# A change to a kernel

A Trainium2 kernel in raw Bass. Each change is traced through the code before it is run; then its result is given, and at the end why.

## The inputs

From the reference program:

~~~python
kernel_name = 'mk_perceiver_d2_seqx_r4_3369b1'
~~~

The reference program's inputs, by name, type and shape:

~~~text
x: float32 [2, 256, 256]
ctx_768: float32 [2, 4096, 192]
L0_xattn_Wq: float32 [256, 1024]
L0_xattn_Wk: float32 [192, 1024]
L0_xattn_Wv: float32 [192, 1024]
L0_xattn_Wo: float32 [1024, 256]
L0_xattn_bo: float32 [256]
L0_xattn_q_down: float32 [256, 32]
L0_xattn_q_up: float32 [32, 1024]
L0_xattn_q_alpha: float32 [1]
L0_xattn_k_down: float32 [192, 32]
L0_xattn_k_up: float32 [32, 1024]
L0_xattn_k_alpha: float32 [1]
L0_xattn_v_down: float32 [192, 32]
L0_xattn_v_up: float32 [32, 1024]
L0_xattn_v_alpha: float32 [1]
L0_xattn_o_down: float32 [1024, 32]
L0_xattn_o_up: float32 [32, 256]
L0_xattn_o_alpha: float32 [1]
L0_xattn_Wk_ipa: float32 [192, 1024]
L0_xattn_Wv_ipa: float32 [192, 1024]
L0_attn_W_in: float32 [1288, 256]
L0_attn_b_in: float32 [1288]
L0_attn_conv_w: float32 [768, 4]
L0_attn_conv_b: float32 [768]
L0_attn_dt_bias: float32 [8]
L0_attn_A_log: float32 [8]
L0_attn_D: float32 [8]
L0_attn_norm_w: float32 [512]
L0_attn_W_out: float32 [256, 512]
L0_attn_b_out: float32 [256]
L0_ffn_gate_w: float32 [8, 256]
L0_ffn_w_gate: float32 [8, 128, 256]
L0_ffn_w_up: float32 [8, 128, 256]
L0_ffn_w_down: float32 [8, 256, 128]
L1_xattn_Wq: float32 [256, 256]
L1_xattn_bq: float32 [256]
L1_xattn_Wk: float32 [192, 256]
L1_xattn_bk: float32 [256]
L1_xattn_Wv: float32 [192, 256]
L1_xattn_bv: float32 [256]
L1_xattn_Wo: float32 [256, 256]
L1_xattn_bo: float32 [256]
L1_xattn_ln_gamma: float32 [256]
L1_xattn_ln_beta: float32 [256]
L1_attn_w_q: float32 [256, 256]
L1_attn_w_k: float32 [256, 256]
L1_attn_w_v: float32 [256, 256]
L1_attn_w_o: float32 [256, 256]
L1_ffn_gate_w: float32 [8, 256]
L1_ffn_beta: float32 [8]
L1_ffn_gate_proj_w: float32 [8, 256, 512]
L1_ffn_up_proj_w: float32 [8, 256, 512]
L1_ffn_down_proj_w: float32 [8, 512, 256]
L1_ffn_shared_gate_w: float32 [1, 256, 512]
L1_ffn_shared_up_w: float32 [1, 256, 512]
L1_ffn_shared_down_w: float32 [1, 512, 256]
~~~

## The kernel

This version passes the check below. Parts that the changes do not touch are left out, as marked.

~~~python
from contextlib import ExitStack
import numpy as np
import concourse.bass as bass
from concourse import mybir
from concourse.alu_op_type import AluOpType as ALU
F32 = mybir.dt.float32
F32R = mybir.dt.float32r
U32 = mybir.dt.uint32
ACT = mybir.ActivationFunctionType
AX = mybir.AxisListType.X
P = 128
B = 2
L = 256
D = 256
T = B * L
TT = T // P
# ... lines 17 to 23 left out
class Core:
    def __init__(self, nc, ctx, args):
# ... lines 26 to 28 left out
        self.ident = self.sbuf(ctx, "ident", [P, P])
        self.ones = self.sbuf(ctx, "ones", [P, P])
        self.psum = ctx.enter_context(nc.psum_tensor("psum_banks", [P, 8, BANK], F32))
    def sbuf(self, ctx, name, shape, dtype=F32, side=None):
        return ctx.enter_context(self.nc.sbuf_tensor(self.unused(name), shape, dtype, side=side or "left"))
    def sem(self, ctx, name, lasting=False):
        semaphore = (self.program if lasting else ctx).enter_context(self.nc.semaphore(self.unused(name)))
        if not lasting:
            assert semaphore.num not in self.counted, "a semaphore that hasn't been cleared since its last use"
            self.counted.add(semaphore.num)
        return semaphore
    def clear_semaphores(self):
# ... lines 41 to 43 left out
        with self.nc.Block() as block:
            @block.gpsimd
            def _(pool):
                for first, last in zip(firsts, lasts):
# ... lines 48 to 54 left out
def setup(core, meanwhile):
    nc = core.nc
    with ExitStack() as ctx:
        x_in = core.sem(ctx, "x_in")
        zeroed = core.sem(ctx, "zeroed")
        with nc.Block() as block:
# ... lines 61 to 67 left out
            def _(pool):
                pool.memset(core.ident[:, :], 0.0).then_inc(zeroed, 1)
                pool.memset(core.ones[:, :], 1.0)
                pool.wait_ge(zeroed, 1)
                pool.affine_select(out=core.ident[:, :], in_=core.ident[:, :], compare_op=ALU.not_equal, fill=1.0,
                                   base=0, pattern=[[-1, P]], channel_multiplier=1)
def layernorm_transposed(core, xnT, tag, meanwhile=None):
    nc, psum = core.nc, core.psum
    with ExitStack() as ctx:
# ... lines 77 to 88 left out
        with nc.Block() as block:
# ... lines 90 to 116 left out
            def _(pe):
                for t in range(TT):
                    pe.wait_ge(xn_ready, t + 1)
                    for c in range(DC):
                        last = pe.transpose(psum[:, c, t * P:(t + 1) * P], xn[:, t, c * P:(c + 1) * P],
                                            core.ident[:, :])
# ... lines 123 to 159 left out
def l0_weights(core, w_parts, s, wk, wv, parts_stored):
    nc, psum = core.nc, core.psum
    wq, raw, up, down, alpha = s.wq, s.raw, s.up, s.down, s.alpha
    with ExitStack() as ctx:
# ... lines 164 to 173 left out
        with nc.Block() as block:
# ... lines 175 to 180 left out
            def _(pe):
                for semaphore, count in s.loads:
                    pe.wait_ge(semaphore, count)
                for i in range(6):
                    last = pe.transpose(psum[0:RANK, i // 4, i % 4 * P:(i % 4 + 1) * P], down[:, i, :], core.ident[:, :])
# ... lines 186 to 224 left out
def l0_queries(core, wq, xnT, qT, last, tokens):
    nc, psum = core.nc, core.psum
    with ExitStack() as ctx:
        q_done = core.sem(ctx, "q_done")
        q_kept = core.sem(ctx, "q_kept")
        with nc.Block() as block:
            @block.sync
            def _(sp):
                for dst, src in last.pairs:
                    sp.dma_start(dst, src).then_inc(last.arrived, 16)
                for step in range(tokens.SLOTS):
                    tokens.start(sp, step)
# ... lines 237 to 272 left out
def l0_last_weights_and_context(core, last, qT, p_ipaT, parts_stored, first_w, tokens, started, cA_hi, cA_lo, cB):
    nc, psum = core.nc, core.psum
    HK = H0 * IPA
    G, SLOTS, STEPS_C = tokens.G, tokens.SLOTS, tokens.STEPS
    tok, wA, wB = last.tok, last.wA, last.wB
    with ExitStack() as ctx:
# ... lines 279 to 284 left out
        top = core.sbuf(ctx, "s_ipa_max", [P, TT * H0])
# ... lines 286 to 303 left out
        with nc.Block() as block:
            @block.sync
            def _(sp):
# ... lines 307 to 310 left out
                for i in range(started, STEPS_C):
                    if i >= SLOTS:
                        sp.wait_ge(turned, i - SLOTS + 1)
                    tokens.start(sp, i)
# ... lines 315 to 318 left out
            def _(pe):
                def turn(i):
                    pe.wait_ge(tokens.arrived[i % SLOTS], 32 * (i // SLOTS + 1))
# ... lines 322 to 324 left out
                    turn_tokens(pe, core, 2 * (i % 2), tokens.tok[:, i % SLOTS, :, :]).then_inc(turned, 1)
                pe.wait_ge(last.arrived, 16 * len(last.pairs))
                pe.transpose(psum[:, 4, 0:B * IPA], tok[:, 0:P], core.ident[0:B * IPA, 0:B * IPA])
                pe.transpose(psum[0:CB, 4, B * IPA:2 * B * IPA], tok[:, P:CD],
                             core.ident[0:B * IPA, 0:B * IPA]).then_inc(tok_turned, 1)
                turn(0)
# ... lines 331 to 337 left out
                turn(1)
                pe.wait_ge(k_ready, 4)
                for b in range(B):
# ... lines 341 to 344 left out
                    turn(2 + b)
                for t in range(TT):
                    pe.wait_ge(sT_kept, t // 2 + 1)
                    done = pe.transpose(psum[:, 4, t * HK:(t + 1) * HK], sT[:, t * P:(t + 1) * P], core.ident[0:HK, 0:HK])
                done.then_inc(s_done, 1)
                for i in range(4, STEPS_C - 1):
                    turn(i)
                pe.wait_ge(soft, 5)
                for t in range(TT):
                    done = pe.transpose(psum[0:HK, 5, t * P:(t + 1) * P],
                                        e[:, t * H0:(t + 1) * H0, :].rearrange("p h k -> p (h k)"), core.ident[:, :])
                done.then_inc(p_turned, 1)
                turn(STEPS_C - 1)
            @block.vector
            def _(dve):
# ... lines 360 to 389 left out
                dve.tensor_reduce(top[:, :], sp, AX, ALU.max).then_inc(soft, 1)
                dve.wait_ge(soft, 1)
                dve.tensor_tensor(s[:, :, :], sp, top[:, :, None].to_broadcast([P, TT * H0, IPA]),
# ... lines 393 to 444 left out
def turn_tokens(pe, core, bank, tok):
    for g in range(4):
        for w in range(2):
            last = pe.transpose(core.psum[:, bank + w, g * P:(g + 1) * P], tok[:, g, w * P:(w + 1) * P], core.ident[:, :])
# ... lines 449 to 454 left out
        self.core, self.b = core, b
# ... lines 456 to 458 left out
        rows = slice(step * self.G * P, (step + 1) * self.G * P)
# ... lines 460 to 462 left out
FIRST_STEP = -1
LAST_STEP = UNITS * STEPS
# ... lines 465 to 478 left out
def steps_of_pieces():
    first, second, top, behind = ({g: [] for g in range(FIRST_STEP, LAST_STEP)} for _ in range(4))
    for m in range(1, UNITS):
        for c in range(CHUNKS):
            if (m, c) != (1, 0):
                second[key_step(m, c)].append(("keys", m, c))
            for i in range(2):
                top[max_step(m, c, i)].append(("max", m, c, i))
# ... lines 487 to 493 left out
    return first, second, top, behind
# ... lines 495 to 500 left out
def l0_attention(core, keep, late, first_w, cA_hi, cA_lo, cB, qT, p_ipaT):
# ... lines 502 to 507 left out
    first, second, top, behind = steps_of_pieces()
    in_bank0 = [("keys", 1, 0)] + [p for g in range(FIRST_STEP, LAST_STEP) for p in first[g] + second[g] + behind[g]]
    before_in_bank0 = dict(zip(in_bank0, [("keys", 0, CHUNKS - 2)] + in_bank0))
    wide = nc.dram_tensor("ctx_second_wide", (N, 2 * P), F32, kind="Internal").ap()
    with ExitStack() as ctx:
# ... lines 513 to 518 left out
        neg_max = core.sbuf(ctx, "neg_max", [P, 4])
# ... lines 520 to 525 left out
        sem = lambda n: core.sem(ctx, n)
# ... lines 527 to 570 left out
        with nc.Block() as block:
# ... lines 572 to 669 left out
            def _(dve):
# ... lines 671 to 705 left out
                def maxima(m):
                    dve.wait_ge(m_read, (m + 1) * CHUNKS * 2)
                    dve.tensor_reduce(neg_max[:, :], part_max[:, :, :, :].rearrange("p h t c -> p (h t) c"), AX,
# ... lines 709 to 768 left out
                for g in range(FIRST_STEP, LAST_STEP):
# ... lines 770 to 774 left out
                    for piece in top[g][:1] + second[g] + top[g][1:] if maximum_first(g) else second[g] + top[g]:
# ... lines 776 to 797 left out
            def _(pe):
# ... lines 799 to 806 left out
                def prepare(piece, alone=False):
# ... lines 808 to 849 left out
                    if kind in ("turn_a", "turn_b"):
                        c, part = piece[2], cA_lo if kind == "turn_a" else cB
                        pe.wait_ge(tok_in[c % 4], (c // 4 + 1) * 32)
                        for g in range(CHUNK // P):
                            tile = slice(c * CHUNK + g * P, c * CHUNK + (g + 1) * P)
                            last = pe.transpose(psum[:, bank, g * P:(g + 1) * P], part[:, tile].bitcast(F32), core.ident[:, :])
                        last.then_inc(turned, 1)
                def spread_maxima(m):
                    pe.wait_ge(max_ready, m + 1)
                    for i in range(2):
                        for h in range(2):
                            at = 2 * h + i
                            last = pe.matmul(psum[rows(h), 1, i * P:(i + 1) * P], neg_max[:, at:at + 1].to_broadcast([P, HD0]),
                                             core.ident[:, :], start=True, stop=True, tile_position=(0, HD0 * h))
# ... lines 864 to 918 left out
                def output_part(step):
                    ident = core.ident
                    if 1 <= step <= 8:
                        pe.wait_ge(o_kept, step)
                    if step in (0, 1):
                        if step == 0:
                            pe.wait_ge(wo_in, 16 * len(o.wo_pairs))
                        for i in range(4):
                            last = pe.transpose(psum[0:RANK, 0, i * P:(i + 1) * P], o.down[:, 4 * step + i, :], ident[:, :])
# ... lines 928 to 933 left out
                    if step == 6:
                        pe.wait_ge(ipa_in, 16 * len(o.ipa_pairs))
                        pe.transpose(psum[:, 0, 0:B * IPA], o.tok[:, 0:P], ident[0:B * IPA, 0:B * IPA])
                        pe.transpose(psum[0:CB, 0, B * IPA:2 * B * IPA], o.tok[:, P:CD],
                                     ident[0:B * IPA, 0:B * IPA]).then_inc(o_turned, 1)
# ... lines 939 to 972 left out
                for g in range(FIRST_STEP, LAST_STEP):
# ... lines 974 to 988 left out
                    for piece in top[g][:1]:
# ... lines 990 to 992 left out
                    for piece in top[g][1:]:
# ... lines 994 to 1002 left out
def l0_cross_attention(core, keep):
# ... lines 1004 to 1006 left out
    with ExitStack() as attention, ExitStack() as late:
# ... lines 1008 to 1011 left out
        with ExitStack() as early:
# ... lines 1013 to 1017 left out
            tokens = ContextLoads(core, early, 0)
# ... lines 1019 to 1022 left out
            l0_queries(core, w_qkv.wq, xnT, qT, last, tokens)
            l0_last_weights_and_context(core, last, qT, p_ipaT, parts_stored, first_w, tokens, tokens.SLOTS, cA_hi, cA_lo, cB)
# ... lines 1025 to 1034 left out
def turned_weights(core, items, tag, loads):
    nc, psum = core.nc, core.psum
    with ExitStack() as ctx:
        turned = core.sem(ctx, tag + "_w_turned")
        kept = [core.sem(ctx, f"{tag}_w_kept{i}") for i in range(2)]
        with nc.Block() as block:
            @block.tensor
            def _(pe):
                for semaphore, count in loads:
                    pe.wait_ge(semaphore, count)
                for i, (src, dst) in enumerate(items):
# ... lines 1046 to 1048 left out
                    pe.transpose(psum[0:cols, i % 8, 0:rows], src, core.ident[0:rows, 0:rows]).then_inc(turned, 1)
            @block.scalar
            def _(act):
                for i, (src, dst) in enumerate(items):
# ... lines 1053 to 1057 left out
            def _(dve):
                for i, (src, dst) in enumerate(items):
# ... lines 1060 to 1063 left out
def start_loads(core, ctx, pairs, tag):
# ... lines 1065 to 1078 left out
    return [(semaphore, 16 * len(lot)) for semaphore, lot in zip(arrived, lots)]
# ... lines 1080 to 1173 left out
def ssm_scan(core, s):
    nc, psum = core.nc, core.psum
    UNITS = B * SH
    with ExitStack() as ctx:
# ... lines 1178 to 1197 left out
        with nc.Block() as block:
# ... lines 1199 to 1213 left out
            def _(pe):
# ... lines 1215 to 1220 left out
                for t in range(TT):
                    if t >= 2:
                        pe.wait_ge(x_ready, t - 1)
                    for c in range(XT):
                        last = pe.transpose(psum[:, 2 + t % 2, c * P:(c + 1) * P], s.xbc[:, c, t * P:(t + 1) * P],
                                            core.ident[:, :])
# ... lines 1227 to 1387 left out
def l0_state_space(core, s):
    with ExitStack() as ctx:
# ... lines 1390 to 1398 left out
        items = [(s.w_in[:, t, c * P:(c + 1) * P], s.w_inT[:, c, t * P:(t + 1) * P])
                 for t in range(full) for c in range(DC)]
        items += [(s.w_in[0:SH, full, c * P:(c + 1) * P], s.w_inT[:, c, full * P:DPROJ]) for c in range(DC)]
        items += [(s.w_out[:, r, c * P:(c + 1) * P], s.w_outT[:, c, r * P:(r + 1) * P])
                  for r in range(DC) for c in range(XT)]
        turned_weights(core, items, "ssm", s.loads)
# ... lines 1405 to 1409 left out
def route(core, xnT, gate_w, beta, top, weight, tag):
    nc, psum = core.nc, core.psum
    with ExitStack() as ctx:
# ... lines 1413 to 1420 left out
        index_f = core.sbuf(ctx, tag + "_index_f", [P, TT, top])
        e = core.sbuf(ctx, tag + "_exp_logit", [P, TT, EX])
        sigmoid = core.sbuf(ctx, tag + "_sigmoid", [P, TT, EX])
        chosen = core.sbuf(ctx, tag + "_chosen", [P, top, TT, EX])
# ... lines 1425 to 1436 left out
        with nc.Block() as block:
# ... lines 1438 to 1447 left out
            def _(pe):
                pe.wait_ge(gate_in, loads)
                for c in range(DC):
                    last = pe.transpose(psum[:, 0, c * EX:(c + 1) * EX], gate[:, c * P:(c + 1) * P],
                                        core.ident[0:EX, 0:EX])
# ... lines 1453 to 1464 left out
            def _(dve):
# ... lines 1466 to 1488 left out
                dve.tensor_copy(index_f[:, :, :], index[:, :, 0:top]).then_inc(index_ready, 1)
# ... lines 1490 to 1494 left out
                for k in range(top):
                    for t in range(TT):
                        out = weight[:, t, :] if top == 1 else chosen[:, k, t, :]
                        dve.scalar_tensor_tensor(out, number[:, :], index_f[:, t, k:k + 1], sigmoid[:, t, :],
                                                 ALU.is_equal, ALU.mult).then_inc(picked, 1)
                if top == 2:
                    dve.wait_ge(picked, top * TT)
# ... lines 1502 to 1512 left out
def l0_mixture(core, s):
    nc, psum, a = core.nc, core.psum, core.args
    with ExitStack() as ctx:
# ... lines 1516 to 1519 left out
        items = []
        for e in range(EX):
            items += [(s.raw[:, k, e, c * P:(c + 1) * P], gate_upT[:, e, k, c, :]) for k in range(2) for c in range(DC)]
            items += [(s.raw_down[:, e, c, :], downT[:, e, c * P:(c + 1) * P]) for c in range(DC)]
        turned_weights(core, items, "moe0", s.loads)
        layernorm_transposed(core, xnT, "moe0")
        route(core, xnT, a["L0_ffn_gate_w"], None, 1, weight, "moe0")
        with ExitStack() as late:
# ... lines 1528 to 1540 left out
            with nc.Block() as block:
                @block.tensor
                def _(pe):
                    for t in range(TT):
                        last = pe.transpose(psum[0:EX, 0, t * P:(t + 1) * P], weight[:, t, :], core.ident[:, :])
                    last.then_inc(turned, 1)
                    pe.wait_ge(weightT_ready, 1)
                    def spread_weight(e):
                        if e >= 1:
                            pe.wait_ge(xs_ready, e)
                        pe.matmul(psum[:, 1, :], core.ident[0:EX, e:e + 1].to_broadcast([EX, P]), weightT[:, :],
# ... lines 1552 to 1614 left out
def fetch_expert(s, engine, slot, sources, at):
    for dst, src, k in zip((s.w_gu[:, slot, 0], s.w_gu[:, slot, 1], s.wd[:, slot]), sources, (DC, DC, MT)):
# ... lines 1617 to 1777 left out
H1, HD1 = 16, 16
GROUP = 4
GROUPS = H1 // GROUP
GD = GROUP * HD1
VW = HD1 + 1
HEAD_PAIRS = H1 // 2
SCALE1 = HD1 ** -0.5
NORM_EPS = 1e-12
def l1x_queries(core, s):
    nc, psum = core.nc, core.psum
    with ExitStack() as ctx:
# ... lines 1789 to 1795 left out
        q_hi = core.sbuf(ctx, "q1_normed_hi", [P, TT, H1, HD1], F32R)
        qn = core.sbuf(ctx, "q1_parts", [P, TT, H1, 4, HD1])
# ... lines 1798 to 1806 left out
        with nc.Block() as block:
            @block.tensor
            def _(pe):
# ... lines 1810 to 1814 left out
                for t in range(TT):
                    pe.wait_ge(qn_ready, 2 * t + 2)
                    for pair in range(HEAD_PAIRS):
                        last = pe.transpose(psum[:, pair, t * P:(t + 1) * P],
                                            qn[:, t, 2 * pair:2 * pair + 2, :, :].rearrange("p h a d -> p (h a d)"),
                                            core.ident[:, :])
# ... lines 1821 to 1825 left out
            def _(dve):
# ... lines 1827 to 1836 left out
                for t in range(TT):
                    dve.tensor_scalar(q_hi[:, t, :, :], s.Qp[:, t, :].rearrange("p (h d) -> p h d", d=HD1),
                                      norm[:, t:t + 1], None, ALU.mult).then_inc(q_hi_ready, 1)
                for t in range(TT):
                    dve.wait_ge(q_hi_ready, t + 1)
                    dve.tensor_copy(qn[:, t, :, 0:2, :],
                                    q_hi[:, t, :, None, :].bitcast(F32).to_broadcast([P, H1, 2, HD1])).then_inc(qn_ready, 1)
                    dve.scalar_tensor_tensor(qn[:, t, :, 2, :], s.Qp[:, t, :].rearrange("p (h d) -> p h d", d=HD1),
# ... lines 1845 to 1847 left out
                for pair in range(0, HEAD_PAIRS, 2):
                    dve.tensor_copy(s.q_parts[:, pair, :], psum[:, pair, :])
            @block.scalar
            def _(act):
# ... lines 1852 to 1857 left out
                for pair in range(1, HEAD_PAIRS, 2):
# ... lines 1859 to 1890 left out
def l1x_keys_values(core, b, s, keys, values, inv_norm, k_ready):
    nc, psum = core.nc, core.psum
    G = 4
    with ExitStack() as ctx:
# ... lines 1895 to 1900 left out
        sem = lambda n: core.sem(ctx, n)
# ... lines 1902 to 1915 left out
        with nc.Block() as block:
            @block.gpsimd
            def _(pool):
                pool.memset(values[:, :, :, :, HD1], 1.0)
# ... lines 1920 to 1938 left out
            def _(pe):
                passes = ((0, cA_hi), (1, cA_hi), (0, cA_lo), (2, cB), (3, cB))
                def turn(c, slot, i):
# ... lines 1942 to 1972 left out
                def chunk(c, slot, after, first=False):
                    project_keys(c, slot)
                    if after:
                        turn(c + 1, *after)
# ... lines 1977 to 1980 left out
                turn(0, 0, 0)
# ... lines 1982 to 1990 left out
            def _(act):
# ... lines 1992 to 1997 left out
                def keys_hi(c, d):
                    act.wait_ge(k_done, c * 2 + d + 1)
                    for half in range(2):
                        rows = slice(GD * half, GD * (half + 1))
# ... lines 2002 to 2023 left out
            def _(dve):
# ... lines 2025 to 2034 left out
                def keys_lo(c, d):
                    for half in range(2):
                        rows, other = slice(GD * half, GD * (half + 1)), slice(GD * (1 - half), GD * (2 - half))
# ... lines 2038 to 2042 left out
                def keep_values(c):
                    for half in range(2):
                        dve.wait_ge(v_done, c * 2 + half + 1)
                        for j in range(2):
                            last = dve.tensor_tensor(
                                values[:, :, bass.ds(c * G + 2 * half + j, 1), :, 0:HD1].rearrange("p g a h d -> p (g a) h d"),
                                psum[:, 4 + half, j * D:(j + 1) * D].rearrange("p (g h d) -> p g h d", h=GROUP, d=HD1),
                                s.bv[:, :].rearrange("p (g h d) -> p g h d", h=GROUP, d=HD1), ALU.add)
# ... lines 2051 to 2077 left out
def load_key_pairs(sp, s, keys, g, half, k_ready):
    cols = slice(half * HT * P, (half + 1) * HT * P)
    for r in range(GROUP):
        hi, lo = GD * (g % 2) + HD1 * r, GD * (1 - g % 2) + HD1 * r
        for i, row in enumerate((hi, lo, hi)):
            to = GD * (r % 2) + HD1 * i
            sp.dma_start(s.k_pairs[to:to + HD1, half, r // 2, :].bitcast(F32),
                         keys[row:row + HD1, g, cols].bitcast(F32)).then_inc(k_ready[half], 16)
def l1x_attention(core, b, s, keys, inv_norm, k_ready):
# ... lines 2087 to 2089 left out
    with ExitStack() as ctx:
        probs = core.sbuf(ctx, "probs1", [P, 4, GROUP, L])
        sem = lambda n: core.sem(ctx, n)
# ... lines 2093 to 2096 left out
        with nc.Block() as block:
# ... lines 2098 to 2118 left out
            def _(pe):
                def scores(step):
# ... lines 2121 to 2126 left out
                    for pair in range(2):
                        for h in range(2):
                            rows = slice(GD * h, GD * (h + 1))
# ... lines 2130 to 2150 left out
def l1x_output(core, s):
    nc, psum = core.nc, core.psum
    with ExitStack() as ctx:
        inv = core.sbuf(ctx, "o1_inv", [P, TT, H1])
# ... lines 2155 to 2162 left out
        sem = lambda n: core.sem(ctx, n)
# ... lines 2164 to 2166 left out
        with nc.Block() as block:
# ... lines 2168 to 2175 left out
            def _(pe):
                for t in range(TT):
                    for g in range(GROUPS):
                        last = pe.transpose(psum[:, t, g * P:(g + 1) * P], s.o_raw[:, g, t * P:(t + 1) * P], core.ident[:, :])
                    last.then_inc(turned, 1)
                for t in range(TT):
                    pe.wait_ge(o_ready, t + 1)
                    for c in range(DC):
                        last = pe.transpose(psum[:, 4 + c, t * P:(t + 1) * P], o[:, t, c * P:(c + 1) * P], core.ident[:, :])
# ... lines 2185 to 2191 left out
            def _(dve):
                for t in range(TT):
                    dve.wait_ge(turned, t + 1)
                    got = psum[:, t, :].rearrange("p (h w) -> p h w", w=32)
                    dve.reciprocal(inv[:, t, :], got[:, :, HD1]).then_inc(o_step, 1)
                    dve.wait_ge(o_step, t + 1)
                    dve.tensor_tensor(o[:, t, :].rearrange("p (h d) -> p h d", d=HD1), got[:, :, 0:HD1],
                                      inv[:, t, :, None].to_broadcast([P, H1, HD1]), ALU.mult).then_inc(o_ready, 1)
# ... lines 2200 to 2230 left out
def l1_cross_attention(core, ctx):
    s = Tiles()
    s.Qp = core.sbuf(ctx, "Qp", [P, TT, D])
    s.q_parts = core.sbuf(ctx, "q1_parts_turned", [P, HEAD_PAIRS, T], F32R)
# ... lines 2235 to 2261 left out
def fetch_l1_self_attention(core, ctx):
    a, s = core.args, Tiles()
    s.cos = core.sbuf(ctx, "rope_cos_t", [P, 2, HD1])
    s.sin = core.sbuf(ctx, "rope_sin_t", [P, 2, HD1])
# ... lines 2266 to 2272 left out
def l1_self_attention(core, s):
    nc, psum = core.nc, core.psum
    with ExitStack() as ctx:
# ... lines 2276 to 2279 left out
        items = []
        for i in range(4):
            for r in range(DC):
                for c in range(DC):
                    dst = woT[:, c, r * P:(r + 1) * P] if i == 3 else qkvT[:, c, i * D + r * P:i * D + (r + 1) * P]
                    items.append((s.raw[:, i, r, c * P:(c + 1) * P], dst))
        turned_weights(core, items, "self", s.loads)
        layernorm_transposed(core, xnT, "self")
        v_flat = core.sbuf(ctx, "v_self", [P, TT * H1 * VW + 16])
        v = v_flat[:, 0:TT * H1 * VW].rearrange("p (t h d) -> p t h d", t=TT, h=H1)
        turned_parts = core.sbuf(ctx, "qk_self_parts_turned", [P, 2, HEAD_PAIRS, T], F32R)
        with ExitStack() as mid:
            qk = core.sbuf(mid, "qk_rotated", [P, TT, 2 * D])
            qk_sin = core.sbuf(mid, "qk_sin", [P, TT, 2 * D])
            qk_hi = core.sbuf(mid, "qk_self_hi", [P, TT, 2 * H1, HD1], F32R)
            parts = core.sbuf(mid, "qk_self_parts", [P, TT, 2, H1, 4, HD1])
# ... lines 2296 to 2299 left out
            rounds = [(side, first) for first in (0, HEAD_PAIRS // 2) for side in range(2)]
            def turned_bank(r, i):
                return 4 * (1 - r % 2) + i
            def turned_to(r, i):
                side, first = rounds[r]
                return turned_parts[:, side, first + i, :]
            with nc.Block() as block:
                @block.gpsimd
                def _(pool):
                    pool.memset(parts[:, :, 0, :, 3, :], 0.0)
                    pool.memset(parts[:, :, 1, :, 3, 1:HD1], 0.0)
                    pool.memset(parts[:, :, 1, :, 3, 0:1], 1.0).then_inc(padded, 1)
                    pool.memset(v[:, :, :, HD1], 1.0)
                    pool.memset(v_flat[:, TT * H1 * VW:], 0.0)
# ... lines 2314 to 2317 left out
                def _(pe):
                    for t in range(TT):
                        if t >= 2:
                            pe.wait_ge(rotated, 3 * (t - 1))
                            pe.wait_ge(v_kept, t - 1)
                        for c in range(DC):
                            last = pe.matmul(psum[:, t % 2, :], xnT[:, c, t * P:(t + 1) * P], qkvT[:, c, 0:2 * D], start=c == 0, stop=c == DC - 1)
                        last.then_inc(qk_done, 1)
                        for c in range(DC):
                            last = pe.matmul(psum[:, 2 + t % 2, 0:D], xnT[:, c, t * P:(t + 1) * P], qkvT[:, c, 2 * D:3 * D], start=c == 0, stop=c == DC - 1)
                        last.then_inc(v_done, 1)
                    pe.wait_ge(padded, 1)
                    for r, (side, first) in enumerate(rounds):
                        if r == 1:
                            pe.wait_ge(rotated, 3 * TT)
                            pe.wait_ge(v_kept, TT)
                        if r >= 2:
                            pe.wait_ge(kept[0], 2 * (r - 1))
                            pe.wait_ge(kept[1], 2 * (r - 1))
                        for t in range(TT):
                            if r == 0:
                                pe.wait_ge(hi_spread, 2 * (t + 1))
                                pe.wait_ge(lo_ready, 2 * (t + 1))
                            for i in range(HEAD_PAIRS // 2):
                                last = pe.transpose(psum[:, turned_bank(r, i), t * P:(t + 1) * P],
                                                    parts[:, t, side, 2 * (first + i):2 * (first + i) + 2, :, :].rearrange("p h a d -> p (h a d)"),
                                                    core.ident[:, :])
                        last.then_inc(turned, 1)
                @block.scalar
                def _(act):
                    def spread_hi(t):
                        act.wait_ge(hi_ready, t + 1)
                        act.activation(parts[:, t, 0, :, 0:2, :], qk_hi[:, t, 0:H1, None, :].bitcast(F32).to_broadcast([P, H1, 2, HD1]),
                                       ACT.Copy).then_inc(hi_spread, 1)
                        k_slots = parts[:, t, 1, :, :, :].rearrange("p h (s two) d -> p h s two d", two=2)[:, :, :, 0, :]
                        act.activation(k_slots, qk_hi[:, t, H1:2 * H1, None, :].bitcast(F32).to_broadcast([P, H1, 2, HD1]),
                                       ACT.Copy).then_inc(hi_spread, 1)
                    for t in range(TT):
                        act.wait_ge(v_done, t + 1)
                        act.activation(v[:, t, :, 0:HD1], psum[:, 2 + t % 2, 0:D].rearrange("p (h d) -> p h d", d=HD1),
                                       ACT.Copy).then_inc(v_kept, 1)
                        if t >= 1:
                            spread_hi(t - 1)
                    spread_hi(TT - 1)
                    for r in range(len(rounds)):
                        act.wait_ge(turned, r + 1)
                        for i in range(2):
                            act.activation(turned_to(r, i), psum[:, turned_bank(r, i), :], ACT.Copy).then_inc(kept[0], 1)
                @block.vector
                def _(dve):
                    def rotate(t):
                        dve.wait_ge(qk_done, t + 1)
                        got = psum[:, t % 2, :].rearrange("p (h d) -> p h d", d=HD1)
                        pairs = psum[:, t % 2, :].rearrange("p (h d two) -> p h d two", d=HD1 // 2, two=2)
                        out = qk_sin[:, t, :].rearrange("p (h d two) -> p h d two", d=HD1 // 2, two=2)
                        signed = sin[:, t % 2, :].rearrange("p (d two) -> p d two", two=2)
                        dve.tensor_tensor(qk[:, t, :].rearrange("p (h d) -> p h d", d=HD1), got,
                                          cos[:, t % 2, None, :].to_broadcast([P, 2 * H1, HD1]), ALU.mult).then_inc(rotated, 1)
                        for part in range(2):
                            dve.tensor_tensor(out[:, :, :, part], pairs[:, :, :, 1 - part],
                                              signed[:, None, :, part].to_broadcast([P, 2 * H1, HD1 // 2]),
                                              ALU.mult).then_inc(rotated, 1)
                    def split(t):
                        whole = qk[:, t, :].rearrange("p (h d) -> p h d", d=HD1)
                        dve.wait_ge(summed, t + 1)
                        dve.tensor_copy(qk_hi[:, t, :, :], whole).then_inc(hi_ready, 1)
                        dve.wait_ge(hi_ready, t + 1)
                        for side, slot in ((0, 2), (1, 1)):
                            heads = slice(side * H1, (side + 1) * H1)
                            dve.tensor_tensor(parts[:, t, side, :, slot, :], whole[:, heads, :], qk_hi[:, t, heads, :].bitcast(F32),
                                              ALU.subtract).then_inc(lo_ready, 1)
                    for t in range(TT):
                        rotate(t)
                        if t >= 1:
                            split(t - 1)
                    split(TT - 1)
                    for r in range(len(rounds)):
                        dve.wait_ge(turned, r + 1)
                        for i in range(2, 4):
                            dve.tensor_copy(turned_to(r, i), psum[:, turned_bank(r, i), :]).then_inc(kept[1], 1)
# ... lines 2398 to 2410 stand in the diff
        o = core.sbuf(ctx, "self_o", [P, TT, D])
        oT = core.sbuf(ctx, "self_oT", [P, DC, T])
        sem = lambda n: core.sem(ctx, n)
# ... lines 2414 to 2420 stand in the diff
            return 2 + 2 * (i % SLOTS)
        with nc.Block() as block:
            @block.sync
            def _(sp):
# ... lines 2425 to 2435 stand in the diff
                    item, bank = items[i], bank_of(i)
                    if i >= SLOTS:
                        other = items[i - SLOTS]
                        pe.wait_ge(ready[other[0]], count[other])
                    if item[0] == "turn":
                        b = item[1]
# ... lines 2442 to 2453 stand in the diff
                            for h in range(2):
                                rows = slice(GD * h, GD * (h + 1))
                                last = pe.matmul(psum[:, bank + h, pair * L:(pair + 1) * L], turned_parts[rows, still, 2 * g + pair, tile],
                                                 turned_parts[rows, moving, 2 * g + pair, whole], start=True, stop=True)
                    last.then_inc(s_done, 1)
                def weigh(item):
                    _, b, g, k = item
                    n = count[item] - 1
                    group = b * GROUPS + g
                    pe.wait_ge(p_ready, n + 1)
                    if k == 0 and group >= 2:
                        pe.wait_ge(kept, group - 1)
                    for r in range(GROUP):
                        at = ((b * QT + k) * H1 + g * GROUP + r) * VW
                        last = pe.matmul(psum[32 * r:32 * r + 32, group % 2, 0:L], v_flat[:, at:at + 32],
                                         probs[:, n % 4, r % 2 * 2 + r // 2, :], start=k == 0, stop=k == QT - 1,
                                         tile_position=(0, 32 * r))
                    last.then_inc(pv_done, 1)
                scores(0)
                scores(1)
                for i, item in enumerate(items):
                    if i + 2 < len(items):
                        scores(i + 2)
                    if item[0] == "exp":
                        weigh(item)
                pe.wait_ge(kept, B * GROUPS)
                for t in range(TT):
                    for g in range(GROUPS):
                        last = pe.transpose(psum[:, t, g * P:(g + 1) * P], o_raw[:, g, t * P:(t + 1) * P], core.ident[:, :])
                    last.then_inc(back, 1)
                for t in range(TT):
                    pe.wait_ge(o_ready, t + 1)
                    for c in range(DC):
                        last = pe.transpose(psum[:, 6 + c, t * P:(t + 1) * P], o[:, t, c * P:(c + 1) * P], core.ident[:, :])
                last.then_inc(o_turned, 1)
                pe.wait_ge(oT_ready, DC)
                for t in range(TT):
                    for c in range(DC):
                        last = pe.matmul(psum[:, t, 0:D], oT[:, c, t * P:(t + 1) * P], woT[:, c, :], start=c == 0, stop=c == DC - 1)
                    last.then_inc(y_done, 1)
            @block.scalar
            def _(act):
                for i, item in enumerate(items):
                    bank = bank_of(i)
                    if item[0] == "exp":
                        n = count[item] - 1
                        act.wait_ge(s_done, i + 1)
                        if n >= 4:
                            act.wait_ge(pv_done, n - 3)
                        act.activation(probs[:, n % 4, :, :], psum[:, bank:bank + 2, :].rearrange("p t (a q) -> p (t a) q", q=L),
                                       ACT.Exp, scale=SCALE1).then_inc(p_ready, 1)
                    if item[0] == "turn":
                        b = item[1]
                        act.wait_ge(s_done, i + 1)
                        act.activation(neg_turned[:, b * L:(b + 1) * L], psum[0:H1, bank, 0:L], ACT.Copy).then_inc(neg_ready, 1)
            @block.vector
            def _(dve):
                def keep(item):
                    _, b, g, k = item
                    if k == QT - 1:
                        dve.wait_ge(pv_done, count[item])
                        dve.tensor_copy(o_raw[:, g, b * L:(b + 1) * L], psum[:, (b * GROUPS + g) % 2, 0:L]).then_inc(kept, 1)
                for i, item in enumerate(items):
                    bank = bank_of(i)
# ... lines 2518 to 2524 stand in the diff
                        keep(items[i - 3])
                for item in items[-3:]:
                    keep(item)
                for t in range(TT):
                    dve.wait_ge(back, t + 1)
                    got = psum[:, t, :].rearrange("p (h w) -> p h w", w=32)
                    dve.reciprocal(inv[:, t, :], got[:, :, HD1]).then_inc(inv_ready, 1)
                    dve.wait_ge(inv_ready, t + 1)
                    dve.tensor_tensor(o[:, t, :].rearrange("p (h d) -> p h d", d=HD1), got[:, :, 0:HD1],
                                      inv[:, t, :, None].to_broadcast([P, H1, HD1]), ALU.mult).then_inc(o_ready, 1)
                dve.wait_ge(o_turned, 1)
                for c in range(DC):
                    dve.tensor_copy(oT[:, c, :], psum[:, 6 + c, :]).then_inc(oT_ready, 1)
                for t in range(TT):
                    dve.wait_ge(y_done, t + 1)
                    dve.tensor_tensor(core.x[:, t, :], core.x[:, t, :], psum[:, t, 0:D], ALU.add)
def store(core, out):
    nc = core.nc
    with ExitStack() as ctx:
        stored = core.sem(ctx, "stored")
        with nc.Block() as block:
            @block.sync
            def _(sp):
                sp.dma_start(out.rearrange("b (t p) d -> p (b t) d", p=P), core.x[:, :, :]).then_inc(stored, 16)
                sp.wait_ge(stored, 16)
def perceiver(nc, args, out):
    with ExitStack() as ctx:
        core = Core(nc, ctx, args)
        with ExitStack() as layer:
            w_state_space, w_mixture = l0_cross_attention(core, layer)
            core.clear_semaphores()
            l0_state_space(core, w_state_space)
            core.clear_semaphores()
            l0_mixture(core, w_mixture)
            core.clear_semaphores()
        with ExitStack() as layer:
            w_self, w_mixture = l1_cross_attention(core, layer)
            core.clear_semaphores()
            l1_self_attention(core, w_self)
            core.clear_semaphores()
            l1_mixture(core, w_mixture)
        store(core, out)
def rope_tables():
    rates = np.power(10000.0, np.arange(8) / 8.0).astype(np.float32)
    angle = (np.arange(L, dtype=np.float32)[:, None] * rates[None, :]).astype(np.float64)
    cos, sin = np.cos(angle).astype(np.float32), np.sin(angle).astype(np.float32)
    return np.repeat(cos, 2, 1), np.stack([-sin, sin], -1).reshape(L, 16)
def kernel(**inputs):
    import concourse.bacc as bacc
    from concourse.bass_utils import run_bass_kernel_spmd
    nc = bacc.Bacc("TRN2", target_bir_lowering=False, num_devices=1)
    cos, sin = rope_tables()
    arrays, args = {}, {}
    for name, value in {**inputs, "rope_cos": cos, "rope_sin": sin}.items():
        value = np.ascontiguousarray(value)
        arrays["in_" + name] = value
        args[name] = nc.dram_tensor("in_" + name, value.shape, mybir.dt.from_np(value.dtype), kind="ExternalInput").ap()
    out = nc.dram_tensor("out", (B, L, D), F32, kind="ExternalOutput").ap()
    perceiver(nc, args, out)
    result = run_bass_kernel_spmd(nc, [arrays], core_ids=[0])
    return result.results[0]["out"]
~~~

## The check

Each version is built for the chip and then run in the instruction-level simulator with its race detector on. The run must end, and the outputs must be finite and agree with the reference within bounds. A version can fail by a data race, a semaphore race, a deadlock, NaN or inf, wrong values, a read of memory that it has not written, or a refusal by the build. The simulator fills memory that was never written with NaN and refuses most reads of bytes that still belong to an earlier tile. The race detector takes semaphore waits and drains, with what follows from them, as order. Queue order serves between TensorE's matmuls and transposes, except in the row-tile case below; on another engine it does not order a compute instruction's write after an earlier compute instruction's read, whatever the distance. It also counts as data races, when nothing orders them, two engines on one PSUM bank and 32-partition quadrant, reads included; two matmuls from different row tiles of one tiling mode into one bank and quadrant; and two Pool instructions in which different Q7 cores both read or both write the same 16 partitions, the cores being counted from each operand's start partition. A wait on an engine's compute instruction covers its earlier compute instructions. Most reads of SBUF or PSUM bytes last written under another tensor's name are refused, padding included.

## Change 1, to the kernel above

~~~diff
--- before.py
+++ after.py
@@ -2398,13 +2398,10 @@
         QT = L // P
         tops = [[("top", b, t, g) for t in range(QT) for g in range(GROUPS)] for b in range(B)]
         exps = [[("exp", b, g, k) for g in range(GROUPS) for k in range(QT)] for b in range(B)]
-        items = tops[0] + [("turn", 0)] + tops[1][:3]
-        for e, top in zip(exps[0], tops[1][3:]):
-            items += [e, top]
-        items += [("turn", 1)] + exps[0][len(tops[1]) - 3:] + exps[1]
+        items = tops[0] + [("turn", 0)] + tops[1] + [("turn", 1)] + exps[0] + exps[1]
         count = {item: sum(other[0] == item[0] for other in items[:i + 1]) for i, item in enumerate(items)}
         probs = core.sbuf(ctx, "self_probs", [P, 4, GROUP, L])
-        neg_max = core.sbuf(ctx, "self_neg_max", [P, TT, 2, HEAD_PAIRS])
+        neg_max = core.sbuf(ctx, "self_neg_max", [P, TT, HEAD_PAIRS, 2])
         neg_turned = core.sbuf(ctx, "self_neg_max_turned", [H1, T], F32R)
         o_raw = core.sbuf(ctx, "self_o_raw", [P, GROUPS, T])
         inv = core.sbuf(ctx, "self_inv", [P, TT, H1])
@@ -2414,7 +2411,7 @@
         s_done, max_ready, neg_ready, p_ready, pv_done, kept, inv_ready, o_ready, back, o_turned, oT_ready, y_done = (
             sem("self_" + n) for n in ("scores_done", "max_ready", "neg_ready", "probs_ready", "pv_done", "o_kept",
                                        "inv_ready", "o_ready", "o_back", "o_turned", "oT_ready", "y_done"))
-        neg_in = sem("self_neg_max_in")
+        neg_in = [sem(f"self_neg_max_in_b{b}") for b in range(B)]
         ready = {"top": max_ready, "turn": neg_ready, "exp": p_ready}
         SLOTS = 3
         def bank_of(i):
@@ -2425,11 +2422,9 @@
                 for b in range(B):
                     tokens = slice(b * L, (b + 1) * L)
                     sp.wait_ge(neg_ready, b + 1)
-                    for h in range(2):
-                        row = GD * h + 3 * HD1
-                        for j in range(HEAD_PAIRS):
-                            sp.dma_start(turned_parts[row:row + 1, 0, j, tokens].bitcast(F32),
-                                         neg_turned[h * HEAD_PAIRS + j:h * HEAD_PAIRS + j + 1, tokens].bitcast(F32)).then_inc(neg_in, 16)
+                    for j in range(HEAD_PAIRS):
+                        rows = turned_parts[3 * HD1:3 * HD1 + GD + 1:GD, 0, j, tokens]
+                        sp.dma_start(rows.bitcast(F32), neg_turned[2 * j:2 * j + 2, tokens].bitcast(F32)).then_inc(neg_in[b], 16)
             @block.tensor
             def _(pe):
                 def scores(i):
@@ -2442,12 +2437,12 @@
                         pe.wait_ge(max_ready, (b + 1) * len(tops[0]))
                         for t in range(QT):
                             last = pe.transpose(psum[0:H1, bank, t * P:(t + 1) * P],
-                                                neg_max[:, b * QT + t, :, :].rearrange("p h j -> p (h j)"), core.ident[:, :])
+                                                neg_max[:, b * QT + t, :, :].rearrange("p j h -> p (j h)"), core.ident[:, :])
                     else:
                         kind, b, x, y = item
                         g, at = (y, x) if kind == "top" else (x, y)
                         if kind == "exp":
-                            pe.wait_ge(neg_in, 16 * H1 * (b + 1))
+                            pe.wait_ge(neg_in[b], 16 * HEAD_PAIRS)
                         tile, whole = slice(b * L + at * P, b * L + (at + 1) * P), slice(b * L, (b + 1) * L)
                         still, moving = (0, 1) if kind == "top" else (1, 0)
                         for pair in range(2):
@@ -2518,7 +2513,7 @@
                     if item[0] == "top":
                         _, b, t, g = item
                         dve.wait_ge(s_done, i + 1)
-                        dve.tensor_reduce(neg_max[:, b * QT + t, :, 2 * g:2 * g + 2],
+                        dve.tensor_reduce(neg_max[:, b * QT + t, 2 * g:2 * g + 2, :].rearrange("p j h -> p h j"),
                                           psum[:, bank:bank + 2, :].rearrange("p h (a k) -> p h a k", k=L), AX, ALU.max,
                                           negate=True).then_inc(max_ready, 1)
                     if i >= 3 and items[i - 3][0] == "exp":
~~~

### Trace

**Step 1. The hunks in order.**
- H1a: `items` becomes tops[0], turn 0, tops[1], turn 1, exps[0], exps[1]. This alters the index `i`, hence `bank_of(i)` and the `s_done` values.
- H1b: `neg_max` goes from [P, TT, 2, 8] to [P, TT, 8, 2].
- H2: `neg_in` becomes a list of two semaphores.
- H3: the sync queue issues 8 DMAs per batch, each of 2 rows, into partitions 48 and 112 of `turned_parts`.
- H4: the turn's transpose source is rearranged "p j h -> p (j h)", and the exp wait becomes `neg_in[b]` at `16 * HEAD_PAIRS`.
- H5: the reduce writes a permuted view of `neg_max`.

**Step 2. The new list by index.** QT = 2 and GROUPS = 4, so each of tops[b] and exps[b] has 8 entries. Indices 0-7 are tops[0], 8 is turn 0, 9-16 are tops[1], 17 is turn 1, 18-25 are exps[0], 26-33 are exps[1]. That makes 34 items, each present once as before, so `count` gives top 1..16, turn 1..2, exp 1..16.

**Step 3. Does the TensorE queue block on itself?** It issues scores(0), scores(1), then scores(i+2) at trip i.
- Trip 6 issues scores(8), turn 0: bank 6, waits `max_ready` 6 for items[5], then `max_ready` 8. Items 0-7 are already issued, and VectorE reduces each on `s_done` i+1 with no other wait before it. It proceeds.
- Trip 9 issues scores(11): bank 6, other = items[8], waits `neg_ready` 1. ScalarE skips tops and meets turn 0 at `s_done` 9. It proceeds.
- Trip 15 issues scores(17), turn 1: bank 6, waits `max_ready` 14, then 16. Item 16 was issued at trip 14. It proceeds.
- Trip 16 issues scores(18), the first exp: bank 2, waits `max_ready` 15 for items[15] and `neg_in[0]` 128. The sync queue needs only `neg_ready` 1 for those DMAs.
- Trip 18 issues scores(20): bank 6, waits `neg_ready` 2 for turn 1, then `weigh` of exp 0 waits `p_ready` 1. ScalarE reaches item 18 after turn 1 and needs `s_done` 19, already issued.
- Trip 24 issues scores(26), the first exp of b = 1: waits `neg_in[1]` 128, which follows `neg_ready` 2.
- Trip 31 issues scores(33); trips 32 and 33 only weigh.

No cycle appears among these.

**Step 4. ScalarE and VectorE during the run of exps.** For n >= 4 ScalarE waits `pv_done` n-3, that is, the weigh of exp n-4. For item 22 (n = 4) this is exp 0, weighed at trip 18. TensorE at trip 20 issues scores(22) after waiting for `p_ready` of item 19 (n = 1), which has no `pv_done` wait. Later, scores(i+2) waits for `p_ready` of items[i-1], which `weigh(items[i-1])` has already waited for at the trip before.

VectorE has no top after index 16. At trip 22 it calls `keep(items[19])`, group 0, k = 1, and waits `pv_done` 2. TensorE's weigh of group 2, k = 0 (item 22) waits `kept` 1, which rests on `pv_done` 2 alone. The last three items are kept by `items[-3:]`, giving `kept` 8. It drains.

**Step 5. PSUM reuse in the new order.** Is a score bank rewritten under a reader? Every i >= 3 waits `ready[other[0]]` at `count[other]`, and each of those semaphores is incremented by one engine in order, attached to the reader. Between kinds: item 18 rewrites banks 2,3 after top 15's reduce; item 19 rewrites banks 4,5 after top 16; item 20 rewrites banks 6,7 after turn 1's ScalarE copy. Row tile h always goes to `bank + h`, so two row tiles do not share a bank. Banks 0 and 1 belong to `weigh`, which rewrites after `kept`. At the end, transposes into banks 0-3 and 6-7 follow `kept` 8 and the `p_ready` 16 wait. These all hold.

**Step 6. The layout of the maxima.** The reduce reads `psum[:, bank:bank + 2, :]` as [P, h, a, 256] and yields [P, h, a]. The output `neg_max[:, bt, 2g:2g+2, :]` is [P, j, h], permuted to [P, h, j]: shape [P, 2, 2], steps 1 and 2 elements, a legal free-dim pattern in SBUF with partitions in dim 0. Score writing uses bank + h and pair 2g + pair, so a is j - 2g. The transpose over (j h), a contiguous run of 16, makes `neg_turned` row 2j + h. For j = 0 the DMA takes rows 0,1; for j = 3 rows 6,7; for j = 7 rows 14,15. Row 2j goes to partition 48 and row 2j+1 to 112. The removed lines put head half h at `GD * h + 3 * HD1` = 48 or 112 for pair j, so every value keeps its destination.

**Step 7. Is the DMA destination legal?** `3 * HD1:3 * HD1 + GD + 1:GD` is 48:113:64, two partitions, with the 64-partition step in dim 0. The Trainium skill's SBUF page restricts compute engines to a one-row step in dim 0. For DMA, its DMA page faults partition steps in non-leading dims; here the step is in the leading dim and the second is 256 contiguous elements. Both sides are [2, 256] fp32 after `.bitcast(F32)`. No rule cited stands against it.

**Step 8. Do the DMAs race with TensorE reads of `turned_parts`?** tops[0] reads side 0 at tokens 0-255, including rows 48 and 112; the batch-0 DMAs follow `neg_ready` 1, which follows `max_ready` 8, so those reads are over. tops[1] may run meanwhile, but reads side 0 at tokens 256-511 only. Batch 1's DMAs write tokens 256-511 after `max_ready` 16, while exps[0] reads side 0 at 0-255. Even a bounding box over partitions 48-112 stays disjoint in columns. Sources: ScalarE's turn 1 writes `neg_turned` columns 256-511 while batch-0 DMAs read 0-255.

**Step 9. Why two semaphores, and are the counts right?** With turn 1 now ahead of exps[0], batch-1 increments can land before the batch-0 wait. A shared counter could be satisfied by a mix. `neg_in[b]` receives exactly 8 x 16 = 128, and the wait is `16 * HEAD_PAIRS` = 128, the full total, so partial completions cannot meet it. No remaining printed line uses `neg_in` as a scalar.

**Step 10. Resources.** `neg_max` keeps its byte size. One semaphore is added; some allocator lines are left out, but there is no evident shortage.

**Step 11. Weighing.** No fault was found. The riskiest new access is the two-partition DMA destination with step 64; its shape is closed by `neg_turned[2 * j:2 * j + 2, tokens]` and its order by `pe.wait_ge(neg_in[b], 16 * HEAD_PAIRS)`. A small remaining doubt is whether the builder takes the stepped slice. The forecast is a pass.

Verdict before the run: it passes the check (chance of passing: 90 in 100).

### Result

The version passed the check. It also gave the right result on a Trainium2 chip.

## Why change 1 passed

A near version failed with a semaphore race:

~~~text
SemaphoreRace: SP (I-20479) increments semaphore 205:self_neg_max_in from 128 to 144 and is not ordered after PE (I-20576)'s wait for it >= 128, which can be met by SP (I-20470) (incremented it to 16), SP (I-20471) (incremented it to 32), SP (I-20472) (incremented it to 48), SP (I-20473) (incremented it to 64), SP (I-20474) (incremented it to 80), SP (I-20475) (incremented it to 96), SP (I-20476) (incremented it to 112), SP (I-20477) (incremented it to 128) and also by SP (I-20471) (incremented it to 32), SP (I-20472) (incremented it to 48), SP (I-20473) (incremented it to 64), SP (I-20474) (incremented it to 80), SP (I-20475) (incremented it to 96), SP (I-20476) (incremented it to 112), SP  [cut]
~~~

From that version to this one:

~~~diff
--- before.py
+++ after.py
@@ -2412,5 +2412,5 @@
             sem("self_" + n) for n in ("scores_done", "max_ready", "neg_ready", "probs_ready", "pv_done", "o_kept",
                                        "inv_ready", "o_ready", "o_back", "o_turned", "oT_ready", "y_done"))
-        neg_in = sem("self_neg_max_in")
+        neg_in = [sem(f"self_neg_max_in_b{b}") for b in range(B)]
         ready = {"top": max_ready, "turn": neg_ready, "exp": p_ready}
         SLOTS = 3
@@ -2425,5 +2425,5 @@
                     for j in range(HEAD_PAIRS):
                         rows = turned_parts[3 * HD1:3 * HD1 + GD + 1:GD, 0, j, tokens]
-                        sp.dma_start(rows.bitcast(F32), neg_turned[2 * j:2 * j + 2, tokens].bitcast(F32)).then_inc(neg_in, 16)
+                        sp.dma_start(rows.bitcast(F32), neg_turned[2 * j:2 * j + 2, tokens].bitcast(F32)).then_inc(neg_in[b], 16)
             @block.tensor
             def _(pe):
@@ -2443,5 +2443,5 @@
                         g, at = (y, x) if kind == "top" else (x, y)
                         if kind == "exp":
-                            pe.wait_ge(neg_in, 16 * HEAD_PAIRS * (b + 1))
+                            pe.wait_ge(neg_in[b], 16 * HEAD_PAIRS)
                         tile, whole = slice(b * L + at * P, b * L + (at + 1) * P), slice(b * L, (b + 1) * L)
                         still, moving = (0, 1) if kind == "top" else (1, 0)
~~~

The likeliest break is the count that TensorE waits on before the first exp. The new `items` puts `("turn", 1)` ahead of `exps[0]`, so `neg_ready` can reach 2 and batch 1's DMAs can start before TensorE's wait for batch 0.

The near version kept one `neg_in` with the wait `16 * HEAD_PAIRS * (b + 1)`, 128 for b = 0. Its message shows that: I-20479 raises the semaphore from 128 to 144, unordered after the wait for >= 128, which other sets of increments can also meet. The Trainium skill's DMA page gives the reason: DMAs finish in parts, and two in flight on one semaphore can fill each other's count.

Here `neg_in = [sem(f"self_neg_max_in_b{b}") for b in range(B)]` gives each batch its own semaphore. Its 8 DMAs add exactly 128, and `pe.wait_ge(neg_in[b], 16 * HEAD_PAIRS)` asks for all of it.

In the earlier passing kernel one semaphore sufficed: the first five exps of batch 0, with their `neg_in` wait, preceded `("turn", 1)` on TensorE's queue, so batch 1's DMAs followed that wait.

The new layout also agrees: row 2j + h of `neg_turned` still reaches partition 48 or 112 for pair j.

The trace in hindsight. Step 9 decided it: with turn 1 ahead of `exps[0]`, "A shared counter could be satisfied by a mix", the fault that the near version's message names, and 8 x 16 = 128 on each semaphore closes it. Step 3's order supports it: turn 1 is scores(17), the first exp scores(18). Steps 6 to 8 also hold on recount.

Step 10 rested on left-out allocator lines; the build settles that the extra semaphore fits. Step 11's doubt about the stepped slice 48:113:64 is settled by the build and the right result on the chip.

To carry over. When a reordering lets a second batch of DMAs start before the wait for the first, check whether both count on one semaphore; a cumulative threshold is sound only while the later increments are ordered after the earlier wait or after the increments that it counts.
